# A change to a kernel

A Trainium2 kernel in Tile for eight cores. Each change is traced through the code before it is run; then its result is given, and at the end why.

## The inputs

From the reference program:

~~~python
kernel_name = 'mk_recurrent_d1_jaxref_r4_f56dfe'
_drawn_inputs = setup_float32
def setup_float32(seed: int=0):
    np.random.seed(seed)
    _w = jnp.asarray
    def _L0_attn_setup():
        import jax, jax.numpy as jnp
        import numpy as np
        HEADS = 16
        key = jax.random.key(0)
        ks = jax.random.split(key, 5)
        B, T, D = (2, 512, 512)
        s = 0.02
        return {'x': jax.random.normal(ks[0], (B, T, D), dtype=jnp.float32), 'Wq': jax.random.normal(ks[1], (D, D), dtype=jnp.float32) * s, 'Wk': jax.random.normal(ks[2], (D, D), dtype=jnp.float32) * s, 'Wv': jax.random.normal(ks[3], (D, D), dtype=jnp.float32) * s, 'Wo': jax.random.normal(ks[4], (D, D), dtype=jnp.float32) * s}
    _L0_attn_in = _L0_attn_setup()
    def _L0_ffn_setup():
        import jax, jax.numpy as jnp
        import numpy as np
        LN_EPS = 1e-05
        Q_EPS = 1e-05
        def ternary_quantize(w):
            scale = jnp.mean(jnp.abs(w))
            return jnp.clip(jnp.round(w / (scale + Q_EPS)), -1.0, 1.0)
        def layernorm(x, gamma, beta):
            mu = jnp.mean(x, axis=-1, keepdims=True)
            var = jnp.mean(jnp.square(x - mu), axis=-1, keepdims=True)
            return (x - mu) * jax.lax.rsqrt(var + LN_EPS) * gamma + beta
        key = jax.random.key(0)
        k_x, k_w = jax.random.split(key)
        B, S, D_IN, D_OUT = (4, 512, 512, 512)
        x = jax.random.normal(k_x, (B, S, D_IN), dtype=jnp.float32)
        std = np.sqrt(2.0 / D_OUT).astype(np.float32)
        weight = jax.random.normal(k_w, (D_OUT, D_IN), dtype=jnp.float32) * std
        bias = jnp.zeros((D_OUT,), dtype=jnp.float32)
        ln_gamma = jnp.ones((D_IN,), dtype=jnp.float32)
        ln_beta = jnp.zeros((D_IN,), dtype=jnp.float32)
        return {'x': x, 'weight': weight, 'bias': bias, 'ln_gamma': ln_gamma, 'ln_beta': ln_beta}
    _L0_ffn_in = _L0_ffn_setup()
    _d = {'L0_attn_x': _L0_attn_in['x'], 'L0_attn_Wq': _L0_attn_in['Wq'], 'L0_attn_Wk': _L0_attn_in['Wk'], 'L0_attn_Wv': _L0_attn_in['Wv'], 'L0_attn_Wo': _L0_attn_in['Wo'], 'L0_ffn_weight': _L0_ffn_in['weight'], 'L0_ffn_bias': _L0_ffn_in['bias'], 'L0_ffn_ln_gamma': _L0_ffn_in['ln_gamma'], 'L0_ffn_ln_beta': _L0_ffn_in['ln_beta']}
    _x0 = _d['L0_attn_x']
    _d['L0_attn_x'] = jax.random.normal(jax.random.fold_in(jax.random.key(0), 1), (2, 2048, 512), dtype=_x0.dtype)
    del _x0
    return _d
def setup_float32(seed=0):
    import zlib
    import numpy as np
    out = dict(_drawn_inputs(seed))
    spreads = {'L0_ffn_bias': (0.0, 0.8), 'L0_ffn_ln_gamma': (1.0, 0.6), 'L0_ffn_ln_beta': (0.0, 0.8)}
    factors = {'L0_attn_Wq': 8.0, 'L0_attn_Wk': 8.0}
    for name, (base, spread) in spreads.items():
        noise = np.random.default_rng([zlib.crc32(name.encode()), seed]).standard_normal(out[name].shape)
        drawn = base * np.exp(spread * noise) if base else spread * noise
        out[name] = jnp.asarray(drawn.astype(out[name].dtype))
    for name, factor in factors.items():
        out[name] = (out[name] * factor).astype(out[name].dtype)
    return out
def setup_inputs():
    return {k: jnp.asarray(v).astype(jnp.bfloat16) for k, v in setup_float32(0).items()}
~~~

## The kernel

This version passes the check below.

~~~python
from concourse import bass, mybir
from concourse.replica_groups import get_cc_xor_peer_info
ACT = mybir.ActivationFunctionType
OP = mybir.AluOpType
BF = mybir.dt.bfloat16
F32 = mybir.dt.float32
ENG = mybir.EngineType
N_CORES = 8
GROUPS = [list(range(N_CORES))]
T = 2048
D = 512
P = 128
NT = T // P
DH = 32
CW = 48
VW = 4 * CW
SCALE = 1.0 / (T ** 0.5)
EPS = 1e-5
CHUNKS = [(0, 256), (256, 512), (768, 512), (1280, 512), (1792, 256)]
OWN_TILES = [[0, 4], [1], [2], [3]]
W = 256
NS = T // W
DIRECT = 5
def input_shard_spec():
    eight = ("core_a", "core_b", "hbm")
    return {
        "L0_attn_x": ("core_a", None, None),
        "L0_attn_Wq": (None, eight),
        "L0_attn_Wk": (None, eight),
        "L0_attn_Wv": (None, eight),
    }
def kernel(tc, ins, outs):
    nc = tc.nc
    x, out = ins["L0_attn_x"], outs[0]
    pid = nc.sync.partition_id()
    grp = nc.sync.snap(pid % 4)
    with (
        tc.sbuf_pool(name="const", bufs=1) as cst,
        tc.sbuf_pool(name="data", bufs=1) as dat,
        tc.sbuf_pool(name="work", bufs=2) as wrk,
        tc.sbuf_pool(name="probs", bufs=12) as prb,
        tc.sbuf_pool(name="hold", bufs=5) as hld,
        tc.psum_pool(name="ps_s", bufs=3) as ps_s,
        tc.psum_pool(name="ps_a", bufs=1) as ps_a,
        tc.psum_pool(name="ps_m", bufs=1) as ps_m,
    ):
        def bank(shape, dt, name):
            return ps_m.tile(shape, dt, name=name, tag="bank")
        def evac(on_act, dst, src):
            if on_act:
                nc.scalar.copy(dst, src)
            else:
                nc.vector.tensor_copy(dst, src)
        def own_of(i):
            k = next(k for k, m in enumerate(OWN_TILES) if i in m)
            r0 = sum(CHUNKS[m][1] // 4 for m in OWN_TILES[k] if m < i)
            return k, r0, CHUNKS[i][1] // 4
        xown = [dat.tile([P, D], BF, name=f"xown{k}") for k in range(4)]
        ends = x[:, :, :].rearrange("o (q r) d -> (o q) r d", r=256)[0:8:7, bass.ds(grp * 64, 64), :]
        nc.sync.dma_start(out=xown[0][:], in_=ends)
        for i in (1, 2, 3):
            t0, w = CHUNKS[i]
            src = x[0:1, t0:t0 + w, :][:, bass.ds(grp * P, P), :].rearrange("o p d -> (o p) d")
            nc.sync.dma_start(out=xown[i][:], in_=src)
        wsb = {}
        for name in ("Wk", "Wq", "Wv"):
            w = cst.tile([P, 4, 64], BF, name=f"w_{name}")
            nc.scalar.dma_start(out=w[:], in_=ins[f"L0_attn_{name}"][:, :].rearrange("(k p) c -> p k c", p=P))
            wsb[name] = w
        fw = cst.tile([P, 4, D], BF, name="fw")
        nc.sync.dma_start(out=fw[:], in_=ins["L0_ffn_weight"][:, :].rearrange("(k p) c -> p k c", p=P))
        wo = cst.tile([P, 4, D], BF, name="wo")
        gb = cst.tile([8, P], BF, name="gb")
        brow = cst.tile([1, D], BF, name="brow")
        def late_loads():
            nc.sync.dma_start(out=gb[0:4, :], in_=ins["L0_ffn_ln_gamma"][:].rearrange("(k p) -> k p", p=P))
            nc.sync.dma_start(out=gb[4:8, :], in_=ins["L0_ffn_ln_beta"][:].rearrange("(k p) -> k p", p=P))
            nc.sync.dma_start(out=brow[:], in_=ins["L0_ffn_bias"][:].rearrange("(o d) -> o d", o=1))
            nc.sync.dma_start(out=wo[:], in_=ins["L0_attn_Wo"][:, :].rearrange("(k p) c -> p k c", p=P))
        half = cst.tile([P, 4], F32, name="half")
        nc.gpsimd.memset(half[:], -0.5)
        idn = cst.tile([P, P], BF, name="idn")
        nc.gpsimd.memset(idn[:], 1.0)
        nc.gpsimd.affine_select(out=idn[:], in_=idn[:], pattern=[[-1, P]], base=0, channel_multiplier=1,
                                compare_op=OP.is_equal, fill=0.0)
        ones = cst.tile([1, P], BF, name="ones")
        nc.vector.memset(ones[:], 1.0)
        warm = cst.tile([1, 1], F32, name="warm")
        nc.scalar.activation(warm[:], half[0:1, 0:1], ACT.Exp)
        V = cst.tile([P, NT, VW], BF, name="V")
        fil = cst.tile([P, D], BF, name="fil")
        nc.vector.memset(fil[:], 0.0)
        ones_f = cst.tile([P, P], F32, name="ones_f")
        hot = cst.tile([P, 80], BF, name="hot")
        ind = cst.tile([64, NT], BF, name="ind")
        def late_constants():
            nc.gpsimd.memset(V[:].rearrange("p j (c e) -> p (j c) e", e=CW)[:, :, DH:CW], 1.0)
            nc.gpsimd.memset(ones_f[:], 1.0)
            nc.gpsimd.memset(hot[:], 0.0)
            nc.gpsimd.memset(hot[:, 15:48:32], 1.0)
            nc.gpsimd.memset(ind[:], 1.0)
            for m in (0, 32):
                d = ind[m:m + 32, :]
                nc.gpsimd.affine_select(out=d, in_=d, pattern=[[-1, NT]], base=-1, channel_multiplier=1,
                                        compare_op=OP.is_ge, fill=0.0)
        def spin(n):
            ps = bank([P, D], F32, "spin")
            for _ in range(n):
                nc.tensor.matmul(ps[:], lhsT=fil[:, 0:P], rhs=fil[:], start=True, stop=True)
        stt = [cst.tile([P, 6], F32, name=f"st{k}") for k in range(4)]
        mv = [cst.tile([P, 2], F32, name=f"mv{k}") for k in range(4)]
        rs = [cst.tile([P, 1], F32, name=f"rs{k}") for k in range(4)]
        xn = [dat.tile([P, D], BF, name=f"xn{k}") for k in range(4)]
        xoT = [dat.tile([P, 4, P], BF, name=f"xoT{k}") for k in range(4)]
        def stats(k):
            nc.vector.bn_stats(stt[k][:], xown[k][:])
            nc.vector.bn_aggr(mv[k][:], stt[k][:])
            nc.vector.tensor_scalar_add(rs[k][:], mv[k][:, 1:2], EPS)
            nc.gpsimd.tensor_tensor(rs[k][:], rs[k][:], half[:, 0:1], op=OP.pow)
        def norm(k):
            nc.vector.tensor_scalar(xn[k][:], xown[k][:], mv[k][:, 0:1], rs[k][:, 0:1], OP.subtract, OP.mult)
        def tr_own(k):
            tp = bank([P, 4, P], BF, "tp")
            for d in range(4):
                nc.tensor.transpose(tp[:, d, :], xn[k][:, d * P:(d + 1) * P], idn[:])
            yield 0.3
            evac(True, xoT[k][:], tp[:])
        def send(dst, src, **pattern):
            cc, sems = link
            sem = sems.pop(0)
            inc = cc.remote_dma_broadcast_einops(dst, src, remote_sem=sem, **pattern)
            cc.wait_inc(sem, inc, acquire=[dst])
        def gather(got, rows):
            cc, sems = link
            sem = sems.pop(0)
            for arm in tc.SwitchCoreId([ENG.Pool], n=128):
                rank = arm.logical % N_CORES
                to = [get_cc_xor_peer_info(arm.logical ^ rank ^ r, r, node_id_4=arm.node_id_4) for r in range(N_CORES)]
                if rank:
                    cc.remote_dma(got[rows, rank, :], got[rows, 0, :], remote_sem=sem, pid=to[rank].peer_pid,
                                  routing_id=to[rank].peer_routing_id, dma_engine_mask=to[rank].peer_dma_mask)
                else:
                    total = sum(bin(to[r].peer_dma_mask).count("1") for r in range(1, N_CORES))
                    cc.wait_inc(sem, total, acquire=[got[rows, :, :]])
        xg = [dat.tile([P, N_CORES, 4, w // 4], BF, name=f"xg{i}") for i, (t0, w) in enumerate(CHUNKS)]
        def share(i):
            k, r0, n = own_of(i)
            send(xg[i][:], xoT[k][:, :, r0:r0 + n], repeat="R p k f -> S p R k f")
        qT, kT = {}, {}
        def place(c):
            i = next(i for i, (t0, w) in enumerate(CHUNKS) if t0 <= c * W < t0 + w)
            n = CHUNKS[i][1] // 4
            return i, (c * W - CHUNKS[i][0]) // n, W // n
        def proj_kq(c, name, ps=None, on_act=False):
            i, g0, ng = place(c)
            if ps is None:
                ps = bank([P, W], F32, "proj")[:]
            pz = ps.rearrange("p (g f) -> p g f", g=ng)
            for k in range(4):
                for b in range(2):
                    nc.tensor.matmul(pz[64 * b:64 * b + 64, :, :], lhsT=wsb[name][:, k, :],
                                     rhs=xg[i][:, 4 * b + g0:4 * b + g0 + ng, k, :], start=k == 0, stop=k == 3,
                                     tile_position=(0, 64 * b), skip_group_check=True)
                yield W * 0.00055
            to = kT if name == "Wk" else qT
            to[c] = dat.tile([P, W], BF, name=f"{name}{c}")
            evac(on_act, to[c][:], ps)
        def proj_v(j):
            i, g0, ng = place(j // 2)
            per = ng // 2
            n = P // per
            ps = bank([P, 2, 64], F32, "vps")
            for b in range(2):
                for k in range(4):
                    for u in range(per):
                        g = g0 + (j % 2) * per + u
                        nc.tensor.matmul(ps[u * n:(u + 1) * n, b, :], lhsT=xg[i][:, 4 * b + g, k, :],
                                         rhs=wsb["Wv"][:, k, :], start=k == 0, stop=k == 3,
                                         tile_position=(0, u * n), skip_group_check=True)
                yield 0.16
            dst = V[:, j, :].rearrange("p (c e) -> p c e", e=CW)[:, :, 0:DH]
            nc.vector.tensor_scalar_mul(dst, ps[:].rearrange("p b (h e) -> p (b h) e", e=DH), 0.5)
        mine = [dat.tile([P, 2, w], BF, name=f"mine{i}") for i, (t0, w) in enumerate(CHUNKS)]
        acc, probs, held, onorm = {}, {}, {}, {}
        def make_bins(c):
            full = [(j, 0, W) for j in range(2 * c)]
            bins = [[(2 * c, 0, W), (2 * c + 1, P, W - P)]]
            return bins + [full[k:k + 2] for k in range(0, len(full), 2)]
        BINS = [make_bins(c) for c in range(NS)]
        def scores(c, q):
            t0 = c * W
            b = BINS[c][q]
            sc = [ps_s.tile([P, 2, 512], F32, name="sc") for h in range(2)]
            at = 0
            for (j, off, n) in b:
                for g in range(4):
                    r = slice(32 * g, 32 * g + 32)
                    nc.tensor.matmul(sc[g % 2][:, g // 2, at:at + n], lhsT=kT[j // 2][r, j % 2 * P:(j % 2 + 1) * P],
                                     rhs=qT[c][r, off:off + n], start=True, stop=True,
                                     tile_position=(32 * g, 0))
                at += n
            for h in range(2):
                pt = prb.tile([P, 2, 512], BF, name="pt")
                nc.scalar.activation(pt[:, :, 0:at], sc[h][:, :, 0:at], ACT.Exp, scale=SCALE)
                at2 = 0
                for (j, off, n) in b:
                    if j * P >= t0:
                        d = pt[:, :, at2:at2 + P]
                        nc.gpsimd.affine_select(out=d, in_=d, pattern=[[0, 2], [1, P]], base=0,
                                                channel_multiplier=-1, compare_op=OP.is_ge, fill=1.0)
                    at2 += n
                probs[c, q, h] = pt
        def masked(dst, j, start):
            dst = dst.rearrange("p (c e) -> p c e", e=CW)[:, :, 0:DH + 1]
            nc.tensor.matmul(dst, lhsT=ind[:, j:j + 1].broadcast_to([64, P]), rhs=vtot[:], start=start, stop=True,
                             skip_group_check=True)
        def values(c, q):
            b = BINS[c][q]
            last = q == len(BINS[c]) - 1
            if q == 0:
                acc[c] = ps_a.tile([P, 2 * VW], F32, name="acc")
            if last and c >= DIRECT:
                for a in range(2):
                    masked(acc[c][:, a * VW:(a + 1) * VW], 2 * c + a, False)
            start = q == 0
            for h in range(2):
                pt = probs.pop((c, q, h))
                at = 0
                for z, (j, off, n) in enumerate(b):
                    for bt in range(2):
                        g = 2 * bt + h
                        for a in range(off // P, 2):
                            c0 = a * VW + g * CW
                            s0 = at + a * P - off
                            nc.tensor.matmul(acc[c][:, c0:c0 + CW], lhsT=pt[:, bt, s0:s0 + P],
                                             rhs=V[:, j, g * CW:(g + 1) * CW], start=start,
                                             stop=last and h == 1 and z == len(b) - 1, skip_group_check=True)
                            start = False
                    at += n
            if last:
                if c >= DIRECT:
                    normalise(c, acc.pop(c)[:])
                else:
                    held[c] = hld.tile([P, 2 * VW], F32, name="held")
                    nc.vector.tensor_copy(held[c][:], acc.pop(c)[:])
        def add_masked(c):
            ps = bank([P, 2 * VW], F32, "mps")
            for a in range(2):
                masked(ps[:, a * VW:(a + 1) * VW], 2 * c + a, True)
            yield 0.25
            h = held.pop(c)
            hz = h[:].rearrange("p (c e) -> p c e", e=CW)[:, :, 0:DH + 1]
            mz = ps[:].rearrange("p (c e) -> p c e", e=CW)[:, :, 0:DH + 1]
            nc.vector.tensor_tensor(hz, hz, mz, OP.add)
            normalise(c, h[:])
        def normalise(c, src):
            s = src.rearrange("p (c e) -> p c e", e=CW)
            rec = wrk.tile([P, 8], F32, name="rec")
            nc.vector.reciprocal(rec[:].unsqueeze(2), s[:, :, DH:DH + 1])
            onorm[c] = dat.tile([P, 2, 2, 2, 64], BF, name=f"o{c}")
            o = onorm[c][:].rearrange("p a b u e -> p (a b) u e")
            nc.vector.tensor_tensor(o[:, :, 0, :].rearrange("p c (h e) -> p c h e", e=DH),
                                    s[:, :, 0:DH].rearrange("p (c h) e -> p c h e", h=2),
                                    rec[:].rearrange("p (c h) -> p c h", h=2).unsqueeze(3)
                                    .broadcast_to([P, 4, 2, DH]), OP.mult)
            nc.vector.tensor_copy(o[:, :, 1, :], o[:, :, 0, :])
        recvs = [dat.tile([P, N_CORES, w // 4], BF, name=f"recv{i}") for i, (t0, w) in enumerate(CHUNKS)]
        gots = [dat.tile([P, N_CORES, D], BF, name=f"got{k}") for k in range(4)]
        def swap(c):
            i, g0, ng = place(c)
            w = CHUNKS[i][1]
            o = onorm.pop(c)
            tp = bank([P, 2, W], BF, "tp")
            for a in range(2):
                for b in range(2):
                    nc.tensor.transpose(tp[:, b, a * P:(a + 1) * P], o[:, a, b, :, :].rearrange("p u e -> p (u e)"), idn[:])
                yield 0.16
            at = c * W - CHUNKS[i][0]
            nc.vector.tensor_copy(mine[i][:, :, at:at + W], tp[:])
            if at + W == w:
                send(recvs[i][:], mine[i][:].rearrange("p b (g f) -> p (b g) f", f=w // 4), rearrange="R p S f -> S p R f")
        vtot = cst.tile([64, 4, DH + 1], BF, name="vtot")
        def tile_sums():
            ps = bank([64, 4, DH + 1], F32, "vs")
            for j in range(NT):
                nc.tensor.matmul(ps[:], lhsT=hot[:, 15 - j:79 - j], rhs=V[:, j, :].rearrange("p (c e) -> p c e", e=CW)[:, :, 0:DH + 1],
                                 start=j == 0, stop=j == NT - 1)
                if j % 4 == 3:
                    yield 0.4
            nc.vector.tensor_copy(vtot[:], ps[:])
            nc.vector.tensor_tensor(vtot[32:64, :, :], ps[32:64, :, :], vtot[32:64, :, :], OP.subtract)
        wqT = cst.tile([P, 4, D], BF, name="wqT")
        wgT = cst.tile([P, 4, D], BF, name="wgT")
        gbT = cst.tile([P, 8], F32, name="gbT")
        betaB = cst.tile([P, 4, P], BF, name="betaB")
        bias2 = cst.tile([P, D], F32, name="bias2")
        wqn = cst.tile([P, 4, D], BF, name="wqn")
        tot = cst.tile([P, 1], F32, name="tot")
        cc2 = cst.tile([P, 4], F32, name="cc2")
        fwf = fw[:].rearrange("p k c -> p (k c)")
        def weight_sum():
            nc.scalar.activation(wqn[:].rearrange("p k c -> p (k c)"), fwf, ACT.Abs, accum_out=tot[:])
        def quantize():
            ps = bank([P, 1], F32, "totp")
            nc.tensor.matmul(ps[:], lhsT=ones_f[:], rhs=tot[:], start=True, stop=True)
            thr = cst.tile([P, 2], F32, name="thr")
            c = 0.5 / (D * D)
            nc.vector.tensor_scalar(thr[:, 0:1], ps[:], c, 0.5 * EPS, OP.mult, OP.add)
            nc.vector.tensor_scalar(thr[:, 1:2], ps[:], -c, -0.5 * EPS, OP.mult, OP.add)
            yield 0.2
            for k in range(4):
                lo = wrk.tile([P, D], BF, name="lo")
                nc.vector.tensor_scalar(lo[:], fw[:, k, :], thr[:, 1:2], None, OP.is_lt)
                nc.vector.scalar_tensor_tensor(wqn[:, k, :], fw[:, k, :], thr[:, 0:1], lo[:], op0=OP.is_gt, op1=OP.subtract)
                yield None
        def gate_terms():
            tg = bank([P, 8], BF, "tg")
            nc.tensor.transpose(tg[:], gb[:], idn[0:8, 0:8])
            yield 0.1
            nc.vector.tensor_copy(gbT[:], tg[:])
            nc.vector.tensor_copy(betaB[:], gbT[:, 4:8].unsqueeze(2).broadcast_to([P, 4, P]))
            den = cst.tile([P, 4], F32, name="den2")
            for k in range(4):
                nc.vector.tensor_scalar(den[:, k:k + 1], mv[k][:, 1:2], 1.0 + EPS, EPS * EPS, OP.mult, OP.add)
            nc.vector.reciprocal(den[:], den[:])
            for k in range(4):
                nc.vector.scalar_tensor_tensor(cc2[:, k:k + 1], mv[k][:, 1:2], EPS, den[:, k:k + 1],
                                               op0=OP.add, op1=OP.mult)
            root = cst.tile([P, 4], F32, name="root")
            nc.gpsimd.memset(root[:], 0.5)
            nc.gpsimd.tensor_tensor(cc2[:], cc2[:], root[:], op=OP.pow)
        def quant_tr(k):
            tp = bank([P, D], BF, "tp")
            for a in range(4):
                nc.tensor.transpose(tp[:, a * P:(a + 1) * P], wqn[:, a, k * P:(k + 1) * P], idn[:])
            yield 0.3
            nc.vector.tensor_copy(wqT[:, k, :], tp[:])
            nc.vector.tensor_scalar(wgT[:, k, :], wqT[:, k, :], gbT[:, k:k + 1], None, OP.mult)
        def gate_bias(z):
            cols = slice(z * 256, (z + 1) * 256)
            ps = bank([P, 256], F32, "bps")
            nc.tensor.matmul(ps[:], lhsT=ones[:], rhs=brow[:, cols], start=True, stop=False)
            for k in range(4):
                nc.tensor.matmul(ps[:], lhsT=betaB[:, k, :], rhs=wqT[:, k, cols], start=False, stop=k == 3)
            yield 0.5
            nc.vector.tensor_copy(bias2[:, cols], ps[:])
        gate = [cst.tile([P, D], F32, name=f"gate{k}") for k in range(4)]
        hs = {}
        def make_gate(a, z):
            cols = slice(z * 256, (z + 1) * 256)
            ps = bank([P, 256], F32, "hps")
            for k in range(4):
                nc.tensor.matmul(ps[:], lhsT=xoT[a][:, k, :], rhs=wgT[:, k, cols], start=k == 0, stop=k == 3)
            yield 0.5
            if z == 0:
                hs[a] = wrk.tile([P, D], F32, name="h")
            nc.vector.scalar_tensor_tensor(hs[a][:, cols], ps[:], cc2[:, a:a + 1], bias2[:, cols], op0=OP.mult, op1=OP.add)
            if z:
                th = wrk.tile([P, D], F32, name="th")
                nc.scalar.activation(th[:], hs[a][:], ACT.Tanh, scale=0.5)
                yield None
                yield None
                nc.vector.scalar_tensor_tensor(gate[a][:], th[:], 1.0, hs[a][:], op0=OP.add, op1=OP.mult)
        def deliver(i, z):
            t0, w = CHUNKS[i]
            own, r0, n = own_of(i)
            rows = slice(r0, r0 + n)
            cols = slice(z * 256, (z + 1) * 256)
            recv, got = recvs[i], gots[own]
            if z == 0:
                pairs = recv[64:P, :, :].rearrange("p (k u) f -> p k u f", u=2)
                nc.vector.tensor_copy(pairs[:, :, 0, :], pairs[:, :, 1, :])
            ps = bank([P, 256], F32, "ops")
            for k in range(4):
                nc.tensor.matmul(ps[rows, :], lhsT=recv[:, 2 * k, :], rhs=wo[:, k, cols], start=k == 0, stop=k == 3,
                                 tile_position=(0, r0), skip_group_check=True)
            yield 0.5
            sg = wrk.tile([P, 256], F32, name="sg")
            nc.vector.tensor_tensor(sg[rows, :], ps[rows, :], gate[own][rows, cols], OP.mult)
            nc.vector.tensor_tensor(got[rows, 0, cols], sg[rows, :], xown[own][rows, cols], OP.add)
            if z == 0:
                return
            gather(got, rows)
            for b in range(2):
                dst = out[b, t0:t0 + w, :].rearrange("(g i) d -> i g d", g=4)
                nc.sync.dma_start(out=dst, in_=got[rows, 4 * b:4 * b + 4, :])
        order = [(c, q) for c in range(NS) for q in range(len(BINS[c]))]
        tasks, done, state = [], set(), {"now": 0, "cur": None}
        def task(at, name, f, *a):
            tasks.append((name, at, f, a))
        def start(t):
            tasks.remove(t)
            state["cur"] = (t[0], t[2](*t[3]))
        def piece():
            if state["cur"] is None:
                t = next((t for t in tasks if t[1] <= state["now"]), None)
                if t is None:
                    return
                start(t)
            name, gen = state["cur"]
            for cost in gen:
                if cost is None:
                    return
            done.add(name)
            state["cur"] = None
        def finished(name):
            while name not in done:
                if state["cur"] is None:
                    start(next(t for t in tasks if t[0] == name))
                piece()
        def run(*gens):
            for g in gens:
                for _ in g:
                    pass
        for j in (2, 3):
            task(0, f"v{j}", proj_v, j)
        for n in ("Wk", "Wq"):
            task(1, f"{n}2", proj_kq, 2, n)
        for j in (4, 5):
            task(1, f"v{j}", proj_v, j)
        for c in (3, 4):
            for n in ("Wk", "Wq"):
                task(3, f"{n}{c}", proj_kq, c, n)
        for j in (6, 7, 8, 9):
            task(4, f"v{j}", proj_v, j)
        task(5, "qz", quantize)
        for c in (5, 6):
            for n in ("Wk", "Wq"):
                task(6, f"{n}{c}", proj_kq, c, n)
        for j in range(10, 16):
            task(7, f"v{j}", proj_v, j)
        task(8, "gt", gate_terms)
        task(8, "sums", tile_sums)
        for c in (0, 1, 2):
            task(10, f"m{c}", add_masked, c)
            task(10, f"s{c}", swap, c)
        for k in range(4):
            task(10, f"qt{k}", quant_tr, k)
        for z in range(2):
            task(12, f"gb{z}", gate_bias, z)
        for z in range(2):
            task(12, f"g0{z}", make_gate, 0, z)
        for z in range(2):
            task(13, f"d0{z}", deliver, 0, z)
        for z in range(2):
            task(12, f"g1{z}", make_gate, 1, z)
        for z in range(2):
            task(13, f"d1{z}", deliver, 1, z)
        for c in (3, 4):
            task(17, f"m{c}", add_masked, c)
            task(17, f"s{c}", swap, c)
        for a in (2, 3):
            for z in range(2):
                task(17, f"g{a}{z}", make_gate, a, z)
        for n in ("Wk", "Wq"):
            task(20, f"{n}7", proj_kq, 7, n)
        for z in range(2):
            task(20, f"d2{z}", deliver, 2, z)
        task(23, "s5", swap, 5)
        task(30, "s6", swap, 6)
        for z in range(2):
            task(33, f"d3{z}", deliver, 3, z)
        queue = []
        def attend():
            c, q = queue.pop(0)
            for j in {j for j, _, _ in BINS[c][q]} & set(range(2, NT)):
                finished(f"v{j}")
            if c >= DIRECT and q == len(BINS[c]) - 1:
                finished("sums")
            values(c, q)
        link = [None, None]
        shared = [t[:] for t in (*xg, *recvs, *gots)]
        with (
            tc.manual_schedule(engines={ENG.PE, ENG.DVE, ENG.Activation, ENG.Pool}),
            tc.collective(replica_groups=GROUPS, shared_outs=shared, sems=15) as cc,
        ):
            link[:] = cc, list(cc.sems)
            late_constants()
            spin(14)
            stats(0)
            stats(1)
            norm(0)
            run(tr_own(0))
            share(0)
            norm(1)
            run(tr_own(1))
            share(1)
            spin(7)
            weight_sum()
            stats(2)
            stats(3)
            norm(2)
            norm(3)
            u = ps_s.tile([P, 2, 512], F32, name="sc")
            run(proj_kq(0, "Wk", u[:, 0, 0:W], True), proj_kq(0, "Wq", u[:, 1, 0:W]), tr_own(2))
            share(2)
            late_loads()
            for k in range(4):
                nc.sync.dma_start(out=gots[k][:, 1:N_CORES, :], in_=fil[:].unsqueeze(1).broadcast_to([P, N_CORES - 1, D]))
            for z, (c, q) in enumerate(order):
                state["now"] = z
                if z == 9:
                    for g in gots:
                        nc.vector.memset(g[:, 1, 0:1], 0.0)
                if q == 0 and c > 1:
                    finished(f"Wk{c}")
                    finished(f"Wq{c}")
                scores(c, q)
                queue.append((c, q))
                if z == 0:
                    u = ps_s.tile([P, 2, 512], F32, name="sc")
                    run(proj_kq(1, "Wk", u[:, 0, 0:W]), proj_kq(1, "Wq", u[:, 1, 0:W], True), tr_own(3))
                    share(3)
                    share(4)
                    run(proj_v(0), proj_v(1))
                    continue
                piece()
                if len(queue) > 2:
                    attend()
                piece()
            while queue:
                piece()
                attend()
            for t in list(tasks):
                finished(t[0])
            run(swap(7), deliver(4, 0), deliver(4, 1))
~~~

## The check

Each version is built for the chip and then run in the instruction-level simulator with its race detector on. The run must end, and the outputs must be finite and agree with the reference within bounds. A version can fail by a data race, a semaphore race, a deadlock, NaN or inf, wrong values, a read of memory that it has not written, or a refusal by the build. The simulator fills memory that was never written with NaN and refuses most reads of bytes that still belong to an earlier tile. Tile gives a tile its slot at its first write; tiles of one tag take their slots in the order in which the code first writes them, while other ready work may be reordered; a deadlock over slots is found when the kernel is built.

## Change 1, to the kernel above

~~~diff
--- before.py
+++ after.py
@@ -12,15 +12,14 @@
 P = 128
 NT = T // P
 DH = 32
-CW = 48
-VW = 4 * CW
+VW = 4 * DH
 SCALE = 1.0 / (T ** 0.5)
 EPS = 1e-5
 CHUNKS = [(0, 256), (256, 512), (768, 512), (1280, 512), (1792, 256)]
 OWN_TILES = [[0, 4], [1], [2], [3]]
 W = 256
 NS = T // W
-DIRECT = 5
+DIRECT = 4
 def input_shard_spec():
     eight = ("core_a", "core_b", "hbm")
     return {
@@ -91,18 +90,16 @@
         fil = cst.tile([P, D], BF, name="fil")
         nc.vector.memset(fil[:], 0.0)
         ones_f = cst.tile([P, P], F32, name="ones_f")
-        hot = cst.tile([P, 80], BF, name="hot")
-        ind = cst.tile([64, NT], BF, name="ind")
+        after = cst.tile([P, NT], BF, name="after")
+        one = cst.tile([P, DH], BF, name="one")
+        zero = cst.tile([P, D], BF, name="zero")
+        vsum = cst.tile([P, NT], F32, name="vsum")
         def late_constants():
-            nc.gpsimd.memset(V[:].rearrange("p j (c e) -> p (j c) e", e=CW)[:, :, DH:CW], 1.0)
             nc.gpsimd.memset(ones_f[:], 1.0)
-            nc.gpsimd.memset(hot[:], 0.0)
-            nc.gpsimd.memset(hot[:, 15:48:32], 1.0)
-            nc.gpsimd.memset(ind[:], 1.0)
-            for m in (0, 32):
-                d = ind[m:m + 32, :]
-                nc.gpsimd.affine_select(out=d, in_=d, pattern=[[-1, NT]], base=-1, channel_multiplier=1,
-                                        compare_op=OP.is_ge, fill=0.0)
+            nc.gpsimd.memset(one[:], 1.0)
+            nc.gpsimd.memset(vsum[:], 0.0)
+            nc.gpsimd.iota(after[:], pattern=[[-1, NT]], base=NT - 1, channel_multiplier=0,
+                           allow_small_or_imprecise_dtypes=True)
         def spin(n):
             ps = bank([P, D], F32, "spin")
             for _ in range(n):
@@ -178,10 +175,9 @@
                                          rhs=wsb["Wv"][:, k, :], start=k == 0, stop=k == 3,
                                          tile_position=(0, u * n), skip_group_check=True)
                 yield 0.16
-            dst = V[:, j, :].rearrange("p (c e) -> p c e", e=CW)[:, :, 0:DH]
-            nc.vector.tensor_scalar_mul(dst, ps[:].rearrange("p b (h e) -> p (b h) e", e=DH), 0.5)
-        mine = [dat.tile([P, 2, w], BF, name=f"mine{i}") for i, (t0, w) in enumerate(CHUNKS)]
-        acc, probs, held, onorm = {}, {}, {}, {}
+            nc.vector.tensor_scalar_mul(V[:, j, :], ps[:].rearrange("p b e -> p (b e)"), 0.5)
+        mine = [dat.tile([64, 2, w], BF, name=f"mine{i}") for i, (t0, w) in enumerate(CHUNKS)]
+        acc, probs, held = {}, {}, {}
         def make_bins(c):
             full = [(j, 0, W) for j in range(2 * c)]
             bins = [[(2 * c, 0, W), (2 * c + 1, P, W - P)]]
@@ -210,85 +206,62 @@
                                                 channel_multiplier=-1, compare_op=OP.is_ge, fill=1.0)
                     at2 += n
                 probs[c, q, h] = pt
-        def masked(dst, j, start):
-            dst = dst.rearrange("p (c e) -> p c e", e=CW)[:, :, 0:DH + 1]
-            nc.tensor.matmul(dst, lhsT=ind[:, j:j + 1].broadcast_to([64, P]), rhs=vtot[:], start=start, stop=True,
-                             skip_group_check=True)
         def values(c, q):
             b = BINS[c][q]
             last = q == len(BINS[c]) - 1
             if q == 0:
-                acc[c] = ps_a.tile([P, 2 * VW], F32, name="acc")
-            if last and c >= DIRECT:
-                for a in range(2):
-                    masked(acc[c][:, a * VW:(a + 1) * VW], 2 * c + a, False)
-            start = q == 0
-            for h in range(2):
-                pt = probs.pop((c, q, h))
-                at = 0
-                for z, (j, off, n) in enumerate(b):
-                    for bt in range(2):
-                        g = 2 * bt + h
-                        for a in range(off // P, 2):
-                            c0 = a * VW + g * CW
-                            s0 = at + a * P - off
-                            nc.tensor.matmul(acc[c][:, c0:c0 + CW], lhsT=pt[:, bt, s0:s0 + P],
-                                             rhs=V[:, j, g * CW:(g + 1) * CW], start=start,
-                                             stop=last and h == 1 and z == len(b) - 1, skip_group_check=True)
-                            start = False
-                    at += n
+                acc[c] = ps_a.tile([P, 2, W], F32, name="acc")
+            ps = acc[c]
+            if q == 0:
+                for g in range(4):
+                    nc.tensor.matmul(ps[32 * g:32 * g + 32, 1, :], lhsT=one[:],
+                                     rhs=after[:, 2 * c:2 * c + 2].unsqueeze(2).broadcast_to([P, 2, P]),
+                                     start=True, stop=False, tile_position=(0, 32 * g), skip_group_check=True)
+            pts = [probs.pop((c, q, h)) for h in range(2)]
+            at = 0
+            for z, (j, off, n) in enumerate(b):
+                for part in range(2):
+                    for g in range(4):
+                        nc.tensor.matmul(ps[32 * g:32 * g + 32, part, off:off + n],
+                                         lhsT=one[:] if part else V[:, j, g * DH:(g + 1) * DH],
+                                         rhs=pts[g % 2][:, g // 2, at:at + n], start=False,
+                                         stop=last and z == len(b) - 1,
+                                         tile_position=(0, 32 * g), skip_group_check=True)
+                at += n
             if last:
                 if c >= DIRECT:
-                    normalise(c, acc.pop(c)[:])
+                    swap(c, acc.pop(c))
                 else:
-                    held[c] = hld.tile([P, 2 * VW], F32, name="held")
+                    held[c] = hld.tile([P, 2, W], F32, name="held")
                     nc.vector.tensor_copy(held[c][:], acc.pop(c)[:])
-        def add_masked(c):
-            ps = bank([P, 2 * VW], F32, "mps")
-            for a in range(2):
-                masked(ps[:, a * VW:(a + 1) * VW], 2 * c + a, True)
-            yield 0.25
-            h = held.pop(c)
-            hz = h[:].rearrange("p (c e) -> p c e", e=CW)[:, :, 0:DH + 1]
-            mz = ps[:].rearrange("p (c e) -> p c e", e=CW)[:, :, 0:DH + 1]
-            nc.vector.tensor_tensor(hz, hz, mz, OP.add)
-            normalise(c, h[:])
-        def normalise(c, src):
-            s = src.rearrange("p (c e) -> p c e", e=CW)
-            rec = wrk.tile([P, 8], F32, name="rec")
-            nc.vector.reciprocal(rec[:].unsqueeze(2), s[:, :, DH:DH + 1])
-            onorm[c] = dat.tile([P, 2, 2, 2, 64], BF, name=f"o{c}")
-            o = onorm[c][:].rearrange("p a b u e -> p (a b) u e")
-            nc.vector.tensor_tensor(o[:, :, 0, :].rearrange("p c (h e) -> p c h e", e=DH),
-                                    s[:, :, 0:DH].rearrange("p (c h) e -> p c h e", h=2),
-                                    rec[:].rearrange("p (c h) -> p c h", h=2).unsqueeze(3)
-                                    .broadcast_to([P, 4, 2, DH]), OP.mult)
-            nc.vector.tensor_copy(o[:, :, 1, :], o[:, :, 0, :])
         recvs = [dat.tile([P, N_CORES, w // 4], BF, name=f"recv{i}") for i, (t0, w) in enumerate(CHUNKS)]
         gots = [dat.tile([P, N_CORES, D], BF, name=f"got{k}") for k in range(4)]
-        def swap(c):
-            i, g0, ng = place(c)
+        def swap(c, src):
+            i = place(c)[0]
             w = CHUNKS[i][1]
-            o = onorm.pop(c)
-            tp = bank([P, 2, W], BF, "tp")
+            at = c * W - CHUNKS[i][0]
+            rec = wrk.tile([P, W], F32, name="rec")
+            nc.vector.reciprocal(rec[:], src[:, 1, :])
             for a in range(2):
+                j = 2 * c + a
+                t = slice(a * P, (a + 1) * P)
                 for b in range(2):
-                    nc.tensor.transpose(tp[:, b, a * P:(a + 1) * P], o[:, a, b, :, :].rearrange("p u e -> p (u e)"), idn[:])
-                yield 0.16
-            at = c * W - CHUNKS[i][0]
-            nc.vector.tensor_copy(mine[i][:, :, at:at + W], tp[:])
+                    r = slice(64 * b, 64 * b + 64)
+                    nc.vector.scalar_tensor_tensor(mine[i][:, b, at + a * P:at + (a + 1) * P], src[r, 0, t], vsum[r, j:j + 1],
+                                                   rec[r, t], op0=OP.add, op1=OP.mult)
             if at + W == w:
-                send(recvs[i][:], mine[i][:].rearrange("p b (g f) -> p (b g) f", f=w // 4), rearrange="R p S f -> S p R f")
-        vtot = cst.tile([64, 4, DH + 1], BF, name="vtot")
+                send(recvs[i][0:64, :, :], mine[i][:].rearrange("p b (g f) -> p (b g) f", f=w // 4), rearrange="R p S f -> S p R f")
+        def release(c):
+            swap(c, held.pop(c))
+            yield None
         def tile_sums():
-            ps = bank([64, 4, DH + 1], F32, "vs")
-            for j in range(NT):
-                nc.tensor.matmul(ps[:], lhsT=hot[:, 15 - j:79 - j], rhs=V[:, j, :].rearrange("p (c e) -> p c e", e=CW)[:, :, 0:DH + 1],
-                                 start=j == 0, stop=j == NT - 1)
-                if j % 4 == 3:
-                    yield 0.4
-            nc.vector.tensor_copy(vtot[:], ps[:])
-            nc.vector.tensor_tensor(vtot[32:64, :, :], ps[32:64, :, :], vtot[32:64, :, :], OP.subtract)
+            ps = bank([P, NT], F32, "vs")
+            for m in range(NT - 1, 0, -1):
+                for g in range(4):
+                    nc.tensor.matmul(ps[32 * g:32 * g + 32, 0:m], lhsT=V[:, m, g * DH:(g + 1) * DH], rhs=one[:, 0:m],
+                                     start=m == NT - 1, stop=m == 1, tile_position=(0, 32 * g), skip_group_check=True)
+            yield 1.0
+            nc.vector.tensor_copy(vsum[:, 0:NT - 1], ps[:, 0:NT - 1])
         wqT = cst.tile([P, 4, D], BF, name="wqT")
         wgT = cst.tile([P, 4, D], BF, name="wgT")
         gbT = cst.tile([P, 8], F32, name="gbT")
@@ -368,8 +341,7 @@
             cols = slice(z * 256, (z + 1) * 256)
             recv, got = recvs[i], gots[own]
             if z == 0:
-                pairs = recv[64:P, :, :].rearrange("p (k u) f -> p k u f", u=2)
-                nc.vector.tensor_copy(pairs[:, :, 0, :], pairs[:, :, 1, :])
+                nc.vector.tensor_copy(recv[64:P, 0::2, :], recv[0:64, 1::2, :])
             ps = bank([P, 256], F32, "ops")
             for k in range(4):
                 nc.tensor.matmul(ps[rows, :], lhsT=recv[:, 2 * k, :], rhs=wo[:, k, cols], start=k == 0, stop=k == 3,
@@ -431,9 +403,8 @@
             task(7, f"v{j}", proj_v, j)
         task(8, "gt", gate_terms)
         task(8, "sums", tile_sums)
-        for c in (0, 1, 2):
-            task(10, f"m{c}", add_masked, c)
-            task(10, f"s{c}", swap, c)
+        for c in (0, 1, 2, 3):
+            task(10, f"s{c}", release, c)
         for k in range(4):
             task(10, f"qt{k}", quant_tr, k)
         for z in range(2):
@@ -446,9 +417,6 @@
             task(12, f"g1{z}", make_gate, 1, z)
         for z in range(2):
             task(13, f"d1{z}", deliver, 1, z)
-        for c in (3, 4):
-            task(17, f"m{c}", add_masked, c)
-            task(17, f"s{c}", swap, c)
         for a in (2, 3):
             for z in range(2):
                 task(17, f"g{a}{z}", make_gate, a, z)
@@ -456,8 +424,6 @@
             task(20, f"{n}7", proj_kq, 7, n)
         for z in range(2):
             task(20, f"d2{z}", deliver, 2, z)
-        task(23, "s5", swap, 5)
-        task(30, "s6", swap, 6)
         for z in range(2):
             task(33, f"d3{z}", deliver, 3, z)
         queue = []
@@ -495,10 +461,12 @@
             run(proj_kq(0, "Wk", u[:, 0, 0:W], True), proj_kq(0, "Wq", u[:, 1, 0:W]), tr_own(2))
             share(2)
             late_loads()
-            for k in range(4):
-                nc.sync.dma_start(out=gots[k][:, 1:N_CORES, :], in_=fil[:].unsqueeze(1).broadcast_to([P, N_CORES - 1, D]))
             for z, (c, q) in enumerate(order):
                 state["now"] = z
+                if z == 3:
+                    nc.vector.memset(zero[:], 0.0)
+                    for g in gots:
+                        nc.sync.dma_start(out=g[:, 1:N_CORES, :], in_=zero[:].unsqueeze(1).broadcast_to([P, N_CORES - 1, D]))
                 if z == 9:
                     for g in gots:
                         nc.vector.memset(g[:, 1, 0:1], 0.0)
@@ -523,4 +491,4 @@
                 attend()
             for t in list(tasks):
                 finished(t[0])
-            run(swap(7), deliver(4, 0), deliver(4, 1))
+            run(deliver(4, 0), deliver(4, 1))
~~~

### Trace

**Step 1. The diff by hunk.**
- Constants: `CW` goes, `VW` is 128, `DIRECT` drops from 5 to 4.
- Constants in SBUF: `hot` and `ind` are replaced by `after` [P,16], `one` [P,32], `zero` [P,512] and `vsum` [P,16]; `V` becomes [P,16,128].
- `proj_v` writes the whole row `V[:, j, :]`; `mine` has 64 partitions; `onorm` goes.
- `masked`, `add_masked` and `normalise` go. `values` accumulates a transposed result in `acc` [P,2,W], and calls `swap(c, acc.pop(c))` for `c >= DIRECT`.
- `swap` becomes a plain function that normalises into `mine` and sends to `recvs[i][0:64]`. `release(c)` wraps it for held chunks. `tile_sums` fills `vsum`.
- `deliver` copies odd slots from partitions 0-63 to even slots in 64-127.
- Tasks: `m*` go, `s0..s3` run `release`, and `s4`, `s5`, `s6` go. The `gots` fill moves to z == 3 from `zero`; the tail loses `swap(7)`.

**Step 2. `acc` and the written bits.** The tile is 2 x 256 x 4 = 2048 bytes, one bank. At q == 0 each of four quadrants gets one `start=True` matmul on columns 256-511, which clears that bank x quadrant. The Trainium skill's PSUM page says that a matmul without the first flag overwrites where the bit is clear and adds where it is set. Part 0 columns 0-255 thus overwrite on the (2c, 0, 256) entry, and (2c+1, 128, 128) adds on columns 128-255. Part 1 adds onto the seed. The arithmetic is right.

**Step 3. Denominator seed.** `after[j]` is 15 - j, exact in bf16, and `one` sums over 128 partitions: 128(15 - j). For c = 0, a = 0 this gives 1920, keys 128..2047, and the diagonal block fills its own masked entries with 1.0. For j = 15 it is 0. The counts agree. The output is written as a 2-D slice while the rhs is [P,2,128]; both have 256 columns, and no printed line shows a builder's check of rank.

**Step 4. `tile_sums`.** m runs 15 to 1, adding V[m] to columns 0..m-1. The first trip starts columns 0-14, m = 8 adds to 0-7, and m = 1 adds to column 0. Column j therefore holds the sum over m > j. `one[:, 0:m]` needs at most 15 of 32 columns. Column 15 of `vsum` stays 0 from `late_constants`. All bytes read are written.

**Step 5. Operands in `swap`.** `src[r,0,t]`, `vsum[r,...]` and `rec[r,t]` all start at partition 64b, so two SBUF inputs share a quadrant when `src` is `held`. With `src` in PSUM there is one PSUM tensor input. The output starts at partition 0 in SBUF, and mapping 32g+e to (b, 32h+e) matches g = 2b+h. This place is closed.

**Step 6. `recv` halves.** The broadcast writes partitions 0-63 for all eight slots. `recv[64:P, 0::2, :]` is then written from `recv[0:64, 1::2, :]`, and matmuls read only even slots over 128 partitions. Each byte they read is therefore covered.

**Step 7. `gots`.** `zero` is memset just before its DMAs at z == 3. The z == 9 memset touches slot 1 of each `got` and so follows the fill. Gathers come later. Slot 0 is written by `deliver`. Semaphore use is 5 shares + 5 sends + 5 gathers = 15, equal to `sems=15`.

**Step 8. Are all sums ready when c = 4 closes?** Orders are c0: 0; c1: 1-2; c2: 3-5; c3: 6-9; c4: 10-14; c5: 15-20. At z the loop attends order z-2, starting at z = 2. Thus (4,4) is attended at z = 16, after 30 pieces in z = 1..15 plus one. A piece runs through numeric yields and stops only at `None`. The pieces are: v2, v3 at z = 1; Wk2, Wq2 at 2; v4, v5 at 3; Wk3, Wq3 at 4; Wk4, Wq4 at 5; v6, v7 at 6; v8, v9 at 7. `qz` takes five pieces, through the first of z = 10, then Wk5. Next come Wq5, Wk6 at 11; Wq6, v10 at 12; v11, v12 at 13; v13, v14 at 14; v15, gt at 15. Piece 31, the first at z = 16, is `sums`. `finished("sums")` then returns at once, and all V tiles and `vsum` are ready.

**Step 9. Is c = 3 already in `mine[2]` by then?** Chunk 2 is (768, 512), holding c = 3 at offset 0 and c = 4 at offset 256. At z = 16 the attend runs `values(4, 4)`, which calls `swap(4, acc.pop(4))`. There `at` = 1024 - 768 = 256, and `if at + W == w` is 512 == 512, so it sends all of `mine[2]`.
The c = 3 half is written only by `release(3)`, task `s3`. `held[3]` exists from z = 11, but `s3` stands after `sums` in the list, behind `s0`, `s1`, `s2`. No `finished("s3")` appears anywhere.
`yield None` makes each release take two pieces: s0 starts in z = 16's second piece, s1 in z = 17's, s2 in z = 18's and s3 in z = 19's. Every one follows the attend of z = 16. Moreover the first task eligible at piece 32 is s0, so no slack in the count can bring s3 forward by seven pieces.

**Step 10. Can an order derived by Tile repair it?** The send reads `mine[2][:, :, 0:256]` with no earlier writer in program order. The vector writes of `release(3)` come later and would be made to follow the send's read. Vector is also under manual schedule. In the passing code `s3` came before `s4` in one task list; that ordering was removed together with `s4`. Nothing writes those bytes first on any core: 64 partitions x 2 x 256 bf16 elements are read unwritten.

**Step 11. The other chunks.** Chunk 0 is sent by s0. Chunk 1 needs s1 then s2, in list order. Chunk 3 has c = 5 attended at z = 22 and c = 6 at z = 29, in order. Chunk 4 has c = 7 alone, attended in the drain loop before `deliver(4, ...)`. Only chunk 2 straddles the border between held and direct.

**Step 12. Weighing.** The certain fault is the broadcast of `mine[2]` before its first half exists. It is met at the send itself, as a read of never-written memory; NaN in `recvs[2]` and the output would be the downstream form. The rank question of step 3 is only a lesser possibility of a build refusal. The forecast is a failure by uninitialised read.

Verdict before the run: it reads memory that it has not written, or goes out of bounds (chance of passing: 4 in 100).

### Result

The version read memory that it had not written, or went out of bounds.

~~~text
concourse.bass_interp.WorkerFailure: Worker process crashed during simulation: 1 (exit code 1), 2 (exit code 1), 3 (exit code 1), 4 (exit code 1), 5 (exit code 1), 6 (exit code 1), 7 (exit code 1), 8 (exit code 1)
Worker 1 raised RuntimeError: Attempt to read data for sbuf tensor mine2_183 (id: 55) accessed memory that's uninitialized
(The other workers' errors are in this exception's `raised`, and on stderr.)
~~~

## Trying a fix

Step 9 found this fault. `mine2_183` in the message is `mine[2]`, read by the send of `swap(4)` before `release(3)` writes columns 0 to 255. A repair can complete `s3` before `values(4, 4)`; the guard in `attend` does so whatever the piece count.

~~~diff
--- before.py
+++ after.py
@@ -434,4 +434,5 @@
             if c >= DIRECT and q == len(BINS[c]) - 1:
                 finished("sums")
+                finished(f"s{DIRECT - 1}")
             values(c, q)
         link = [None, None]
~~~

`held[3]` exists from z = 11 and `sums` is finished first, so `release(3)` can fill its half just before `swap(4)` sends. Later direct chunks find `s3` done. `recvs[2]` is now sent before `recvs[0]`, but every core takes its semaphores in that same order. No new tile is added. The remaining risk is a race or wrong value in the delivery code that the early stop hid. Chance of passing: 85 in 100.

The patched version passed the check.

The pass confirms that completing `s3` before `values(4, 4)` cures the fault in the simulator; the patched version was not run on a chip. Only `s3` is pulled forward. The sending of `recvs[2]` before `recvs[0]` comes from change 1 itself, whose `swap(4)` already ran before `s0`, and not from the patch. Another place is the send in `swap`, which could wait until both halves of `mine[2]` are written.

## Why change 1 failed

A send reads what stands before it in program order, and nothing sends the chunk again; the code shows both. Before the change one task list, with `s3` ahead of `s4`, kept that order.

A chip would be harmed too (not run): leftover SBUF bytes would go to the four cores of slots g = 0 and g = 1 as the attention result for tokens 768 to 1023.

The trace in hindsight. Steps 8 and 9 decided it, and both hold: the schedule recounts to `sums` as piece 31 and `s3` from piece 38. Step 11's claim that only chunk 2 straddles held and direct also holds; the patched version orders that chunk alone and passes.

Step 3 left open whether the 2-D output against the [P,2,128] operand is accepted. The simulation started, so the build accepted it, and the patched version keeps those lines. Step 10 rested partly on how Tile would order the later writes against the send. The missing earlier writer suffices without it.

To carry over. When a change makes some chunks finish inline while others stay queued as tasks, check each buffer that both kinds fill. The call that triggers its send must come after every other writer of the bytes sent in program order, counted through the task list.
